# A change to a kernel

A Trainium2 kernel in Tile. Each change is traced through the code before it is run; then its result is given, and at the end why.

## The inputs

From the reference program:

~~~python
kernel_name = 'mk_decoder_preln_d2_seqx_r4_3b2358'
~~~

The reference program's inputs, by name, type and shape:

~~~text
x: float32 [16, 112, 512]
ctx_2048: float32 [16, 375, 512]
mask_BxSx4224_bf0: bool [16, 112, 1056]
L0_attn_weight_qkv: float32 [768, 512]
L0_attn_weight_proj: float32 [512, 512]
L0_xattn_ln_w: float32 [512]
L0_xattn_ln_b: float32 [512]
L0_xattn_wq: float32 [2048, 512]
L0_xattn_wq_scale: float32 []
L0_xattn_q_in_scale: float32 [512]
L0_xattn_wqx: float32 [2048, 512]
L0_xattn_wqx_scale: float32 []
L0_xattn_qx_in_scale: float32 [512]
L0_xattn_wk: float32 [1024, 512]
L0_xattn_wk_scale: float32 []
L0_xattn_k_in_scale: float32 [512]
L0_xattn_wv: float32 [1024, 512]
L0_xattn_wv_scale: float32 []
L0_xattn_v_in_scale: float32 [512]
L0_xattn_w_kv_x: float32 [2048, 512]
L0_xattn_qln_w: float32 [128]
L0_xattn_qln_b: float32 [128]
L0_xattn_kln_w: float32 [128]
L0_xattn_kln_b: float32 [128]
L0_xattn_qxln_w: float32 [128]
L0_xattn_qxln_b: float32 [128]
L0_xattn_kxln_w: float32 [128]
L0_xattn_kxln_b: float32 [128]
L0_xattn_wproj: float32 [512, 4096]
L0_xattn_proj_w_scale: float32 []
L0_xattn_proj_in_scale: float32 []
L0_xattn_proj_smooth: float32 [4096]
L0_ffn_gate_w: float32 [512, 8]
L0_ffn_w1: float32 [8, 512, 448]
L0_ffn_w2: float32 [8, 448, 512]
L0_ffn_w3: float32 [8, 512, 448]
L0_ffn_sw1: float32 [512, 448]
L0_ffn_sw2: float32 [448, 512]
L0_ffn_sw3: float32 [512, 448]
L0_ffn_expert_bias: float32 [8]
L1_attn_Wq: float32 [512, 512]
L1_attn_bq: float32 [512]
L1_attn_Wk: float32 [512, 512]
L1_attn_bk: float32 [512]
L1_attn_Wv: float32 [512, 512]
L1_attn_bv: float32 [512]
L1_attn_Wo: float32 [512, 512]
L1_attn_bo: float32 [512]
L1_xattn_wq: float32 [512, 512]
L1_xattn_wk: float32 [512, 512]
L1_xattn_wv: float32 [512, 512]
L1_xattn_wo: float32 [512, 512]
L1_ffn_W_up: float32 [2048, 512]
L1_ffn_W_gate: float32 [2048, 512]
L1_ffn_W_down: float32 [512, 2048]
~~~

## The kernel

This version passes the check below. Parts that the changes do not touch are left out, as marked.

~~~python
import math
from contextlib import ExitStack
import concourse.bass as bass
import concourse.tile as tile
from concourse import mybir
# ... lines 6 to 11 stand in the diff
AF = mybir.ActivationFunctionType
ALU = mybir.AluOpType
AX = mybir.AxisListType
PSUM = bass.MemoryType.PSUM
DRAM = bass.MemoryType.DRAM
P = 128
B, S, D = 16, 112, 512
SC = 375
CC = 125
NCH = 3
KC = D // P
GB = 4
NB = B // GB
NT = GB * S
E, HID = 8, 448
HC = 112
MW = 2 * KC * HID + 4 * D
MT = (2 * B * S + E * (P - 1)) // P
FQ = 4
SLOTS, SLOT = 4, 6144
NEG = -1.0e30
EPS = 1e-5
ROUND = 1.5 * 2.0**23
FP8_MAX = 448.0
V_LNW, V_LNB, V_INS, V_QLN, V_KLN, V_QXLN, V_KXLN, V_SMOOTH, V_BQ, V_BK, V_END = (
    0, 4, 8, 24, 26, 28, 30, 32, 64, 68, 72,
)
S_WQ, S_WK, S_WV, S_WQX, S_PIN, S_PW, S_END = 0, 1, 2, 3, 4, 5, 6
def bc(ap, shape):
    return ap.to_broadcast(shape)
class Ctx:
    pass
def chunks(slot, at, c, n, rows=P):
    return slot[:rows, at : at + c * n].rearrange("p (c n) -> p c n", c=c)
def row_stats(k, rows, t):
    nc, n = k.nc, len(rows)
    st = k.small.tile([t, n, 6], F32, tag="bn_st", name="bn_st")
    mv = k.small.tile([t, n, 2], F32, tag="bn_mv", name="bn_mv")
    rs = k.small.tile([t, n], F32, tag="bn_rs", name="bn_rs")
    for i, r in enumerate(rows):
        nc.vector.bn_stats(st[:, i, :], r)
        nc.vector.bn_aggr(mv[:, i, :], st[:, i, :])
    nc.scalar.activation(rs, mv[:, :, 1], AF.Sqrt, bias=k.eps[:t])
    nc.vector.reciprocal(rs, rs)
    return mv, rs
def normalize(k, dst, src, mv, rs, i):
    k.nc.vector.tensor_scalar(
        dst, src, mv[:, i, 0:1], rs[:, i : i + 1], ALU.subtract, ALU.mult
    )
def transposed(k, src, t):
    ps = k.psum.tile([P, KC, t], F32, tag="tr", name="ps_xt", bufs=2)
    for c in range(KC):
        k.nc.tensor.transpose(ps[:, c, :], src[:, c * P : (c + 1) * P], k.ident[:t, :t])
    return ps
def block_xt(k, wk, rows, t):
    nc = k.nc
    xt = wk.tile([P, KC, len(rows) * t], F32, tag="xt", name="xt", bufs=2)
    mv, rs = row_stats(k, rows, t)
    for i, r in enumerate(rows):
        xn = wk.tile([t, D], F32, tag="xn", name="xn", bufs=2)
        normalize(k, xn, r, mv, rs, i)
        nc.scalar.copy(xt[:, :, i * t : (i + 1) * t], transposed(k, xn, t))
    return xt
def softmax_rows(k, wk, ps, t, n, kk, scale, mask):
    nc = k.nc
    sc = wk.tile([t, n, kk], F32, tag="sm_s", name="sm_s", bufs=3)
    mx = k.small.tile([t, n], F32, tag="sm_m", name="sm_m")
    sm = k.small.tile([t, n], F32, tag="sm_d", name="sm_d")
    if mask is not None:
        nc.vector.scalar_tensor_tensor(
            sc, ps, scale, bc(mask.unsqueeze(1), [t, n, kk]), ALU.mult, ALU.add
        )
        src, scale = sc, 1.0
    else:
        src = ps
    nc.vector.tensor_reduce(mx, src, AX.X, ALU.max)
    nc.vector.tensor_tensor(sc, src, bc(mx.unsqueeze(2), [t, n, kk]), ALU.subtract)
    nc.scalar.activation(sc, sc, AF.Exp, scale=scale)
    nc.vector.tensor_reduce(sm, sc, AX.X, ALU.add)
    nc.vector.reciprocal(sm, sm)
    nc.gpsimd.tensor_tensor(sc, sc, bc(sm.unsqueeze(2), [t, n, kk]), ALU.mult)
    return sc
def narrow_heads(k, wk, xt, t, ng, qw, q_evac, kw, k_evac, v_of, scale, mask):
    nc, n = k.nc, ng * t
    at = wk.tile([P, KC, GB * t], F32, tag="at", name="at", bufs=2)
    for g in range(KC):
        qp = k.psum.tile([P, 512], F32, tag="mm", name="ps_q", bufs=3)
# ... lines 99 to 102 left out
        qt = wk.tile([P, GB * t], F32, tag="qt", name="qt", bufs=2)
        q_evac(qt[:, :n], qp[:, :n], g)
        kp = k.psum.tile([P, 512], F32, tag="mm", name="ps_k", bufs=3)
# ... lines 106 to 118 left out
            ps = k.psum.tile([t, 4, t], F32, tag="sc", name="ps_s", bufs=2)
            nc.tensor.matmul(ps, qt[:, tok], kd[:, :, tok], start=True, stop=True)
            pr = softmax_rows(k, wk, ps, t, 4, t, scale, mask)
            pt = k.psum.tile([t, 4, t], F32, tag="tr", name="ps_pt", bufs=2)
            for j in range(4):
                nc.tensor.transpose(pt[:, j, :], pr[:, j, :], k.ident[:t, :t])
            ptt = wk.tile([t, 4, t], F32, tag="ptt", name="ptt", bufs=2)
            nc.scalar.copy(ptt, pt)
            av = k.psum.tile([P, t], F32, tag="acc", name="ps_av", bufs=1)
# ... lines 128 to 134 left out
def out_rows(k, at, w, i, t, nk=KC):
    po = k.psum.tile([t, D], F32, tag="mm", name="ps_o", bufs=3)
# ... lines 137 to 147 left out
def stage_attn0(k):
    nc, slot = k.nc, k.slots["attn0", 0]
    wq = chunks(slot, 0, KC, 512)
    wkk = chunks(slot, 2048, KC, 128)
    wv = chunks(slot, 2560, KC, 128)
    wo = chunks(slot, 3072, KC, 512)
    with k.tc.tile_pool(name="s1", bufs=1) as wk:
# ... lines 155 to 171 left out
        rows = [k.x_rows[:, i, :] for i in range(total)]
        for i, row in enumerate(rows):
            nc.scalar.dma_start(out=row, in_=k.a["x_sb"][i * P : (i + 1) * P, :])
        for t0 in range(0, total, GB):
# ... lines 176 to 179 left out
                pv = k.psum.tile([P, P], F32, tag="mm", name="ps_v", bufs=3)
# ... lines 181 to 193 left out
            for i in range(ng):
                po = out_rows(k, at, wo, i, P)
                row = rows[t0 + i]
                nc.vector.tensor_tensor(row, row, po, ALU.add)
                nc.sync.dma_start(
                    out=k.x_dram[(t0 + i) * P : (t0 + i + 1) * P, :], in_=row
                )
    load_next(k)
def load_residual(k):
    rows = k.x_dram.rearrange("(s b) d -> b s d", b=B)
    for b in range(B):
        k.nc.sync.dma_start(out=k.x[:, b, :], in_=rows[b])
def to_fp8(k, y, m, t):
    nc = k.nc
    nc.vector.tensor_scalar(y, y, FP8_MAX, -FP8_MAX, ALU.min, ALU.max)
    nc.vector.tensor_scalar(m.bitcast(U16), y.bitcast(U16), 0x7F80, None, ALU.bitwise_and)
    nc.vector.tensor_scalar(m, m, 2.0**-6, 1.5 * 2.0**20, ALU.max, ALU.mult)
    nc.vector.tensor_tensor(t, y, m, ALU.add)
    nc.vector.tensor_tensor(t, t, m, ALU.subtract)
def head_norm(k, wk, x, t, n):
    nc = k.nc
    mean = k.small.tile([t, n], F32, tag=f"hn_m{n}", name="hn_m")
    var = k.small.tile([t, n], F32, tag=f"hn_v{n}", name="hn_v")
    sq = wk.tile([t, n, P], F32, tag="sq", name="sq", bufs=1)
    nc.vector.tensor_reduce(mean, x, AX.X, ALU.add)
    nc.vector.tensor_scalar(mean, mean, 1.0 / P, None, ALU.mult)
    nc.vector.tensor_tensor(x, x, bc(mean.unsqueeze(2), [t, n, P]), ALU.subtract)
    nc.scalar.activation(sq, x, AF.Square)
    nc.vector.tensor_reduce(var, sq, AX.X, ALU.add)
    nc.scalar.activation(var, var, AF.Sqrt, bias=k.eps[:t], scale=1.0 / P)
    nc.vector.reciprocal(var, var)
    nc.gpsimd.tensor_tensor(x, x, bc(var.unsqueeze(2), [t, n, P]), ALU.mult)
def scaled_shift(k, dst, src, at):
    k.nc.scalar.activation(
        dst, src, AF.Identity, bias=k.vec[:, at + 1 : at + 2], scale=k.vec[:, at : at + 1]
    )
def project_heads(k, wk, av, acc, wp, h0, first, last):
    nc = k.nc
    y = wk.tile([P, 4, S], BF16, tag="cat_y", name="cat_y", bufs=2)
    m = wk.tile([P, 4, S], BF16, tag="cat_m", name="cat_m", bufs=2)
    t = wk.tile([P, 4, S], F32, tag="cat_t", name="cat_t", bufs=2)
    nc.vector.tensor_tensor(
        y, av, bc(k.r_smooth[:, h0 : h0 + 4].unsqueeze(2), [P, 4, S]), ALU.mult
    )
    to_fp8(k, y, m, t)
    for h in range(4):
        nc.tensor.matmul(
            acc, t[:, h, :], wp[:, h, :], start=first and h == 0, stop=last and h == 3
        )
def add_scaled(k, b, acc):
# ... lines 244 to 331 stand in the diff
    nc.vector.tensor_reduce(mx, src, AX.X, ALU.max)
    nc.vector.tensor_scalar(mx, mx, -scale, None, ALU.mult)
    nc.scalar.activation(dst, src, AF.Exp, bias=mx, scale=scale, accum_out=sums)
def stage_fp8_cross(k):
    nc = k.nc
    slots = [k.slots["cross", q] for q in range(4)]
    scale = 1.0 / math.sqrt(P)
    with k.tc.tile_pool(name="s2b", bufs=1) as wk:
        for b in range(B):
            xq = wk.tile([P, KC, S], F32, tag="xq", name="xq", bufs=2)
# ... lines 342 to 344 left out
            acc = k.psum.tile([S, D], F32, tag="acc", name="ps_acc", bufs=1)
# ... lines 346 to 352 left out
                pq = k.psum.tile([S, 512], F32, tag="mm", name="ps_q", bufs=3)
# ... lines 354 to 360 left out
                    pkv = k.psum.tile([CC, 4, P], F32, tag="mm", name="ps_kv", bufs=3)
# ... lines 362 to 370 left out
                qt = wk.tile([P, 4, S], F32, tag="qt", name="qt", bufs=2)
                ps = k.psum.tile([P, 4, S], F32, tag="tr", name="ps_t", bufs=2)
# ... lines 373 to 375 left out
                kt = wk.tile([P, 2, SC], F32, tag="kt", name="kt", bufs=2)
                for g in range(2):
                    ps = k.psum.tile([P, NCH, CC], F32, tag="tr", name="ps_t", bufs=2)
# ... lines 379 to 386 left out
                    ps = k.psum.tile([S, SC], F32, tag="sc", name="ps_s", bufs=2)
                    nc.tensor.matmul(ps, qt[:, h, :], kt[:, h // 2, :], start=True, stop=True)
                    pr = wk.tile([S, SC], F32, tag="pr", name="pr", bufs=6)
# ... lines 390 to 396 left out
                ptt = wk.tile([CC, NCH, 4, S], F32, tag="ptt", name="ptt", bufs=1)
                for ch in range(NCH):
                    pt = k.psum.tile([CC, 4, S], F32, tag="tr", name="ps_pt", bufs=2)
# ... lines 400 to 404 left out
                av = k.psum.tile([P, 4, S], F32, tag="mm", name="ps_av", bufs=3)
# ... lines 406 to 420 left out
    bias = wk.tile([S, E], F32, tag="gbias", name="gbias")
    nc.sync.dma_start(out=bias, in_=k.a["gate_bias"].partition_broadcast(S))
    sh = [S, B, E]
# ... lines 424 to 431 left out
    ps = k.psum.tile(sh, F32, tag="acc", name="ps_g", bufs=1)
# ... lines 433 to 471 left out
    sh = [S, B, E]
# ... lines 473 to 481 left out
    within = k.psum.tile(sh, F32, tag="acc", name="ps_w", bufs=1)
# ... lines 483 to 485 left out
    per_b = k.psum.tile(sh, F32, tag="acc", name="ps_b", bufs=1)
    nc.tensor.matmul(per_b, ones, sel, start=True, stop=True)
    tot = new("g_tot", sh)
# ... lines 489 to 503 left out
    first = new("g_first", [S, E])
    nc.vector.tensor_tensor(first, end, nt, ALU.subtract)
    tiles = new("g_ti", [S, MT])
    nc.gpsimd.iota(
        tiles, pattern=[[1, MT]], base=0, channel_multiplier=0, allow_small_or_imprecise_dtypes=True
# ... lines 509 to 524 left out
    tab = k.psum.tile([P, 2, MT], F32, tag="acc", name="ps_tab", bufs=1)
    slots = []
# ... lines 527 to 537 left out
        slot = new(f"g_slot{i}", [S, B], I32)
        nc.vector.scalar_tensor_tensor(slot, t, float(P), pos, ALU.mult, ALU.add)
        slots.append(slot)
        what = new(f"g_what", [S, B, 2, MT])
        at = what[:, :, 0, :]
# ... lines 543 to 561 left out
    idx, weight = new("g_idx", [P, MT], I32), new("g_w", [P, MT])
# ... lines 563 to 569 left out
def moe_weights(slot):
    return (
        chunks(slot, 0, KC, HID), chunks(slot, KC * HID, KC, HID),
        chunks(slot, 2 * KC * HID, 4, D, HC),
    )
def shared_expert(k, wk, xt, g):
    nc = k.nc
    w1, w3, w2 = moe_weights(k.slots["shared", 0])
    tok = slice(g * NT, (g + 1) * NT)
    hs = []
    for f in range(4):
        cols = slice(f * HC, (f + 1) * HC)
        p1 = k.psum.tile([HC, NT], F32, tag="sc", name="ps_1", bufs=2)
        p3 = k.psum.tile([HC, NT], F32, tag="mm", name="ps_3", bufs=3)
        for pp, w in ((p1, w1), (p3, w3)):
            for c in range(KC):
                nc.tensor.matmul(pp, w[:, c, cols], xt[:, c, tok], start=c == 0, stop=c == 3)
        sl = wk.tile([P, NT], F32, tag="sl", name="sl", bufs=2)
# ... lines 588 to 591 left out
    for i in range(GB):
        b = g * GB + i
        po = k.psum.tile([S, D], F32, tag="mm", name="ps_o", bufs=3)
        for f in range(4):
            nc.tensor.matmul(
# ... lines 597 to 605 stand in the diff
    nc.scalar.copy(xt, transposed(k, xg, P))
    p1 = k.psum.tile([P, HID], F32, tag="sc", name="ps_1", bufs=2)
    p3 = k.psum.tile([P, HID], F32, tag="mm", name="ps_3", bufs=3)
    for pp, w in ((p1, w1), (p3, w3)):
        for c in range(KC):
            nc.tensor.matmul(pp, xt[:, c, :], w[:, c, :], start=c == 0, stop=c == 3)
    gate = weight[:, j : j + 1]
    sl = wk.tile([P, HID], F32, tag="sl", name="sl", bufs=2)
# ... lines 614 to 619 stand in the diff
    ht = wk.tile([HC, 4, P], F32, tag="ht", name="ht", bufs=2)
    nc.vector.tensor_copy(ht, ps)
    po = k.psum.tile([P, D], F32, tag="mm", name="ps_y", bufs=3)
# ... lines 623 to 629 stand in the diff
    with k.tc.tile_pool(name="s3", bufs=1) as wk:
        xt = wk.tile([P, KC, B * S], F32, tag="xts", name="xts")
        for g in range(NB):
            rows = [k.x[:, g * GB + i, :] for i in range(GB)]
            mv, rs = row_stats(k, rows, S)
            for i in range(GB):
                b = g * GB + i
                xn = wk.tile([P, D], F32, tag="row", name="xn", bufs=5)[:S]
# ... lines 638 to 641 left out
        idx, weight, slots, expert = routes(k, wk, hot, gate)
        for g in range(NB // 2):
            shared_expert(k, wk, xt, g)
        k.order = [n for n in range(SLOTS) if n != k.order[k.turn]]
        for j in range(MT):
            e = nc.sync.value_load(expert[:, j : j + 1], min_val=0, max_val=E - 1)
            slot = new_slot(k, "expert")
# ... lines 649 to 671 stand in the diff
        nc.gpsimd.memset(mask, 0.0)
        nc.gpsimd.affine_select(
            out=mask, in_=mask, pattern=[[-1, S]], compare_op=ALU.is_ge, fill=NEG,
            base=0, channel_multiplier=1,
        )
        rows = wk.tile([S, 2, D], F32, tag="rows", name="rows")
        nc.sync.dma_start(out=rows, in_=k.a["attn1_rows"].partition_broadcast(S))
        diagonals(k, wk, NT)
        def q_evac(dst, src, g):
            nc.vector.tensor_scalar(
                dst, src, k.vec[:, V_BQ + g : V_BQ + g + 1], root, ALU.add, ALU.mult
            )
        def k_evac(dst, src, g, j):
# ... lines 685 to 690 stand in the diff
                pv = out_rows(k, xt, wv, i, S)
                nc.vector.tensor_tensor(vn[:, i, :], pv, rows[:, 0, :], ALU.add)
            at = narrow_heads(
                k, wk, xt, S, GB,
# ... lines 695 to 699 left out
            for i in range(GB):
                b = g * GB + i
                po = out_rows(k, at, wo, i, S)
# ... lines 703 to 716 stand in the diff
            kt = wk.tile([P, KC, NT], F32, tag="kt", name="kt")
            for n, (dst, w) in enumerate(((qt, wq), (kt, wkk))):
                for f in range(KC):
                    pp = k.psum.tile([P, NT], F32, tag="mm", name="ps_p", bufs=3)
                    for c in range(KC):
                        nc.tensor.matmul(
                            pp, w[:, c, f * P : (f + 1) * P], xt[:, c, :],
# ... lines 724 to 734 stand in the diff
                nc.sync.dma_start(
                    out=cn, in_=k.a["ctx_2048"][b].rearrange("(a p) d -> p a d", p=CC)
                )
                vn = wk.tile([S, D], F32, tag="vn", name="vn", bufs=2)
                nc.scalar.copy(vn, out_rows(k, xt, wv, i, S))
                ps = k.psum.tile([S, SC + S], F32, tag="sc", name="ps_s", bufs=2)
# ... lines 741 to 748 left out
                pr = wk.tile([S, SC + S], F32, tag="pr", name="pr", bufs=2)
# ... lines 750 to 753 left out
                pt = k.psum.tile([CC, 4, S], F32, tag="tr", name="ps_pt", bufs=2)
# ... lines 755 to 759 left out
                ptt = wk.tile([CC, 4, S], F32, tag="ptt", name="ptt", bufs=2)
# ... lines 761 to 763 left out
                for f in range(KC):
# ... lines 765 to 769 left out
                    nc.tensor.matmul(
                        av[:, f, :], vn[:, cols], ptt[:S, NCH, :], start=False, stop=True
                    )
                at = wk.tile([P, KC, S], F32, tag="at", name="at", bufs=2)
# ... lines 774 to 855 stand in the diff
    at = 0
    for src in parts:
        n = src.shape[1]
        k.nc.sync.dma_start(out=slot[:, at : at + n], in_=src)
        at += n
# ... lines 861 to 871 stand in the diff
    stage_cross1, stage_ffn,
)
@with_exitstack
def program(ctx: ExitStack, tc: tile.TileContext, a, out):
# ... lines 876 to 880 left out
    k.wpool = ctx.enter_context(tc.tile_pool(name="weights", bufs=1))
    k.small = ctx.enter_context(tc.tile_pool(name="small", bufs=3))
    k.psum = ctx.enter_context(tc.tile_pool(name="psum", bufs=1, space=PSUM))
    dram = ctx.enter_context(tc.tile_pool(name="dram", bufs=1, space=DRAM))
# ... lines 885 to 890 stand in the diff
    k.eps = const.tile([P, 1], F32, tag="eps", name="eps")
    nc.gpsimd.memset(k.eps, EPS)
    k.vec = const.tile([P, V_END], F32, tag="vec", name="vec")
    nc.scalar.dma_start(out=k.vec, in_=a["vecs"])
# ... lines 895 to 897 left out
    nc.vector.reciprocal(k.r_ins, k.vec[:, V_INS : V_INS + 16])
    k.r_smooth = const.tile([P, 32], F32, tag="r_smooth", name="r_smooth")
    nc.vector.reciprocal(k.r_smooth, k.vec[:, V_SMOOTH : V_SMOOTH + 32])
    k.c_proj = const.tile([P, 1], F32, tag="c_proj", name="c_proj")
# ... lines 902 to 911 stand in the diff
    import numpy as np
    c = np.ascontiguousarray
    def kxm(w):
        n, kk = w.shape
        return w.T.reshape(kk // P, P, n).transpose(1, 0, 2)
    def pack(*parts):
        return np.concatenate([w.reshape(P, -1) for w in parts], axis=1)
# ... lines 919 to 922 left out
    def four(w, q):
        n = w.shape[0] // 4
        return w[n * q : n * (q + 1)]
# ... lines 926 to 941 left out
    got = {
# ... lines 943 to 947 left out
        "cross_w": np.stack([cross_w(q) for q in range(4)]),
        "ffn_w": np.stack([ffn_w(q) for q in range(FQ)]),
        "vecs": np.concatenate([v.reshape(-1, P).T for v in cols], axis=1),
        "scalars": np.stack([i[f"L0_xattn_{n}"].reshape(()) for n in scalars])[None],
# ... lines 952 to 960 stand in the diff
    w1, w2, w3, sw1, sw2, sw3 = (i[f"L0_ffn_{n}"] for n in ("w1", "w2", "w3", "sw1", "sw2", "sw3"))
    got["L0_ffn_gate_w"] = i["L0_ffn_gate_w"]
    got["shared_w"] = expert_w(sw1, sw3, sw2)[None]
    got["moe_w"] = np.stack([expert_w(w1[e], w3[e], w2[e]) for e in range(E)])
# ... lines 965 to 980 left out
~~~

## The check

Each version is built for the chip and then run in the instruction-level simulator with its race detector on. The run must end, and the outputs must be finite and agree with the reference within bounds. A version can fail by a data race, a semaphore race, a deadlock, NaN or inf, wrong values, a read of memory that it has not written, or a refusal by the build. The simulator fills memory that was never written with NaN and refuses most reads of bytes that still belong to an earlier tile. Tile gives a tile its slot at its first write; tiles of one tag take their slots in the order in which the code first writes them, while other ready work may be reordered; a deadlock over slots is found when the kernel is built. The race detector takes semaphore waits and drains, with what follows from them, as order. Queue order serves between TensorE's matmuls and transposes, except in the row-tile case below; on another engine it does not order a compute instruction's write after an earlier compute instruction's read, whatever the distance. It also counts as data races, when nothing orders them, two engines on one PSUM bank and 32-partition quadrant, reads included; two matmuls from different row tiles of one tiling mode into one bank and quadrant; and two Pool instructions in which different Q7 cores both read or both write the same 16 partitions, the cores being counted from each operand's start partition. A wait on an engine's compute instruction covers its earlier compute instructions. Most reads of SBUF or PSUM bytes last written under another tensor's name are refused, padding included.

## Change 1, to the kernel above

~~~diff
--- before.py
+++ after.py
@@ -6,6 +6,7 @@
 from concourse._compat import with_exitstack
 from concourse.masks import make_identity
 F32 = mybir.dt.float32
+F32R = mybir.dt.float32r
 BF16 = mybir.dt.bfloat16
 U16 = mybir.dt.uint16
 I32 = mybir.dt.int32
@@ -244,88 +245,211 @@
     k.nc.vector.scalar_tensor_tensor(
         k.x[:, b, :], acc, k.c_proj[:S], k.x[:, b, :], ALU.mult, ALU.add
     )
+def rsqrt(k, dst, src, scale, bias):
+    nc, n = k.nc, src.free_size()
+    nc.gpsimd.tensor_scalar(dst, src, scale, bias, ALU.mult, ALU.add)
+    nc.gpsimd.tensor_tensor(
+        dst, dst, bc(k.minus_half[: dst.shape[0]], [dst.shape[0], n]), ALU.pow
+    )
+def round_fp8(k, wk, y, dst, scale=None):
+    nc = k.nc
+    m = wk.tile([P, 4, S], BF16, tag="r8_m", name="r8_m", bufs=2)
+    t = wk.tile([P, 4, S], F32, tag="r8_t", name="r8_t", bufs=2)
+    nc.vector.tensor_scalar(y, y, FP8_MAX, -FP8_MAX, ALU.min, ALU.max)
+    nc.vector.tensor_scalar(m.bitcast(U16), y.bitcast(U16), 0x7F80, None, ALU.bitwise_and)
+    nc.vector.tensor_scalar(m, m, 2.0**-6, 1.5 * 2.0**20, ALU.max, ALU.mult)
+    nc.vector.tensor_tensor(t, y, m, ALU.add)
+    nc.gpsimd.tensor_tensor(dst, t, m, ALU.subtract)
+class SelfWeights:
+    PARTS = ((0, 512, 0), (2048, 256, 4), (3072, 256, 8), (4096, 512, None))
+    def __init__(self, k, q, wk=None):
+        homes = (3, 0) if q % 2 else (1, 2)
+        self.hi, self.lo = (new_slot(k, "self", F32R, n) for n in homes)
+        spare = None if wk else new_slot(k, "raw", F32, 3)
+        for n in range(3):
+            if wk:
+                raw = wk.tile([P, 2048], F32, tag="raw", name="raw", bufs=2)
+            else:
+                raw = spare[:, 2048 * n : 2048 * (n + 1)]
+            k.nc.sync.dma_start(out=raw, in_=k.a["self_w"][q][:, 2048 * n : 2048 * (n + 1)])
+            for at, width, scale in self.PARTS:
+                if at // 2048 == n:
+                    self.part(k, raw[:, at % 2048 : at % 2048 + 4 * width], at, width, scale)
+    def part(self, k, raw, at, width, scale):
+        nc = k.nc
+        w = raw.rearrange("p (c n) -> p c n", c=4)
+        for c in range(4):
+            col = k.c_proj if scale is None else k.w_cols[:, scale + c : scale + c + 1]
+            nc.scalar.activation(w[:, c], w[:, c], AF.Copy, scale=col)
+        if at < 3072:
+            heads = raw.rearrange("p (h d) -> p h d", d=P)
+            n = heads.shape[1]
+            mean = k.small.tile([P, n], F32, tag="w_mean", name="w_mean")
+            nc.vector.tensor_reduce(mean, heads, AX.X, ALU.add)
+            nc.vector.tensor_scalar(mean, mean, 1.0 / P, None, ALU.mult)
+            nc.vector.tensor_tensor(heads, heads, bc(mean.unsqueeze(2), [P, n, P]), ALU.subtract)
+        for c in range(4):
+            cols = slice(at + c * width, at + (c + 1) * width)
+            nc.scalar.copy(self.hi[:, cols], w[:, c])
+            nc.gpsimd.tensor_tensor(
+                self.lo[:, cols], w[:, c], self.hi[:, cols].bitcast(F32), ALU.subtract
+            )
+    def get(self, what):
+        at, width, _ = self.PARTS[what]
+        return [chunks(w, at, 4, width) for w in (self.hi, self.lo)]
+def two_parts(k, out, lhs, w, first=True, last=True):
+    n = w[0].shape[1]
+    for c in range(n):
+        for i in range(2):
+            k.nc.tensor.matmul(
+                out, lhs(c), w[i][:, c, :], start=first and c == 0 and i == 0,
+                stop=last and c == n - 1 and i == 1,
+            )
+def quantize(k, wk, b):
+    nc = k.nc
+    x = k.x[:, b, :]
+    st = k.small.tile([S, 6], F32, tag="qz_st", name="qz_st")
+    mv = k.small.tile([S, 2], F32, tag="qz_mv", name="qz_mv")
+    rs = k.small.tile([S, 1], F32, tag="qz_rs", name="qz_rs")
+    nc.vector.bn_stats(st, x)
+    nc.vector.bn_aggr(mv, st)
+    rsqrt(k, rs, mv[:, 1:2], 1.0 + EPS, EPS * EPS)
+    xn = wk.tile([S, D], F32, tag="xn", name="xn", bufs=2)
+    nc.vector.tensor_scalar(xn, x, mv[:, 0:1], rs, ALU.subtract, ALU.mult)
+    ps = transposed(k, xn, S)
+    xq = wk.tile([P, 3, KC, S], F32R, tag="xq", name="xq", bufs=2)
+    for v in range(4):
+        y = wk.tile([P, 4, S], BF16, tag="r8_y", name="r8_y", bufs=3)
+        for c in range(KC):
+            at = 4 * v + c
+            nc.scalar.activation(
+                y[:, c, :], ps[:, c, :], AF.Identity, bias=k.q_bias[:, at : at + 1],
+                scale=k.q_gain[:, at : at + 1],
+            )
+        if v < 3:
+            round_fp8(k, wk, y, xq[:, v])
+        else:
+            xqx = wk.tile([P, KC, S], F32, tag="xqx", name="xqx", bufs=1)
+            round_fp8(k, wk, y, xqx)
+            cols = k.vec[:, V_INS + 12 : V_INS + 16]
+            nc.gpsimd.tensor_tensor(xqx, xqx, bc(cols.unsqueeze(2), [P, KC, S]), ALU.mult)
+            nc.sync.dma_start(out=k.xqx_dram[b], in_=xqx)
+    nc.sync.dma_start(out=k.xq_dram[b], in_=xq.bitcast(F32))
+    return xq
+class SelfUnit:
+    def __init__(self, k, wk, q, b, w, xq):
+        self.k, self.wk, self.q, self.b, self.w, self.xq = k, wk, q, b, w, xq
+    def project(self):
+        k, wk, nc, xq = self.k, self.wk, self.k.nc, self.xq
+        pq = k.psum.tile([S, 4, P], F32, tag="mm", name="ps_q", bufs=3)
+        two_parts(k, pq, lambda c: xq[:, 0, c, :], self.w.get(0))
+        pkv = k.psum.tile([S, 4, P], F32, tag="mm", name="ps_kv", bufs=3)
+        for i in (1, 2):
+            two_parts(k, pkv[:, 2 * i - 2 : 2 * i, :], lambda c: xq[:, i, c, :], self.w.get(i))
+        self.v = wk.tile([S, 2, P], F32, tag="v", name="v", bufs=4)
+        sq = wk.tile([S, 6, P], F32, tag="sq", name="sq", bufs=1)
+        var = k.small.tile([S, 6], F32, tag="su_v", name="su_v")
+        self.qk = wk.tile([S, 6, P], F32, tag="qk", name="qk", bufs=2)
+        nc.scalar.activation(sq[:, :4], pq, AF.Square)
+        nc.vector.tensor_reduce(var[:, :4], sq[:, :4], AX.X, ALU.add)
+        nc.scalar.activation(sq[:, 4:], pkv[:, :2, :], AF.Square)
+        nc.vector.tensor_reduce(var[:, 4:], sq[:, 4:], AX.X, ALU.add)
+        rsqrt(k, var, var, 1.0 / P, EPS)
+        for at, n, ps in ((0, 4, pq), (4, 2, pkv[:, :2, :])):
+            nc.vector.tensor_tensor(
+                self.qk[:, at : at + n], ps, bc(var[:, at : at + n].unsqueeze(2), [S, n, P]),
+                ALU.mult,
+            )
+        nc.scalar.copy(self.v, pkv[:, 2:, :])
+    def transpose(self):
+        k, wk, nc = self.k, self.wk, self.k.nc
+        self.qt = wk.tile([P, 4, S], F32, tag="qt", name="qt", bufs=2)
+        self.kt = wk.tile([P, 2, S], F32, tag="kt", name="kt", bufs=2)
+        for dst, h0, n, at in ((self.qt, 0, 4, V_QLN), (self.kt, 4, 2, V_KLN)):
+            ps = k.psum.tile([P, n, S], F32, tag="tr", name="ps_t", bufs=2)
+            for h in range(n):
+                nc.tensor.transpose(ps[:, h, :], self.qk[:, h0 + h, :], k.ident[:S, :S])
+            scaled_shift(k, dst, ps, at)
+    def scores(self):
+        k, wk, nc = self.k, self.wk, self.k.nc
+        scale = 1.0 / math.sqrt(P)
+        ps = k.psum.tile([S, 4, S], F32, tag="sc", name="ps_s", bufs=2)
+        for h in range(4):
+            nc.tensor.matmul(
+                ps[:, h, :], self.qt[:, h, :], self.kt[:, h // 2, :], start=True, stop=True
+            )
+        mx = k.small.tile([S, 4], F32, tag="su_m", name="su_m")
+        sums = k.small.tile([S, 4], F32, tag="su_s", name="su_s")
+        self.pr = wk.tile([S, 4, S], F32, tag="pr", name="pr", bufs=3)
+        nc.vector.tensor_reduce(mx, ps, AX.X, ALU.max)
+        nc.vector.tensor_scalar(mx, mx, -scale, None, ALU.mult)
+        for h in range(4):
+            nc.scalar.activation(
+                self.pr[:, h, :], ps[:, h, :], AF.Exp, bias=mx[:, h : h + 1], scale=scale,
+                accum_out=sums[:, h : h + 1],
+            )
+        nc.vector.reciprocal(sums, sums)
+        nc.gpsimd.tensor_tensor(self.pr, self.pr, bc(sums.unsqueeze(2), [S, 4, S]), ALU.mult)
+    def transpose_probs(self):
+        k, wk, nc = self.k, self.wk, self.k.nc
+        ps = k.psum.tile([S, 4, S], F32, tag="tr", name="ps_pt", bufs=2)
+        for h in range(4):
+            nc.tensor.transpose(ps[:, h, :], self.pr[:, h, :], k.ident[:S, :S])
+        self.pt = wk.tile([S, 4, S], F32, tag="pt", name="pt", bufs=2)
+        nc.scalar.copy(self.pt, ps)
+    def values(self):
+        k, wk, nc = self.k, self.wk, self.k.nc
+        av = k.psum.tile([P, 4, S], F32, tag="sc", name="ps_av", bufs=2)
+        for g in range(2):
+            nc.tensor.matmul(
+                av[:, 2 * g : 2 * g + 2, :], self.v[:, g, :], self.pt[:, 2 * g : 2 * g + 2, :],
+                start=True, stop=True,
+            )
+        y = wk.tile([P, 4, S], BF16, tag="r8_y", name="r8_y", bufs=3)
+        smooth = k.r_smooth[:, 4 * self.q : 4 * self.q + 4]
+        nc.vector.tensor_tensor(y, av, bc(smooth.unsqueeze(2), [P, 4, S]), ALU.mult)
+        self.o = wk.tile([P, 4, S], F32R, tag="r8_o", name="r8_o", bufs=2)
+        round_fp8(k, wk, y, self.o)
+    def output(self):
+        k, nc = self.k, self.k.nc
+        acc = k.psum.tile([S, D], F32, tag="acc", name="ps_acc", bufs=1)
+        two_parts(k, acc, lambda h: self.o[:, h, :], self.w.get(3))
+        nc.vector.tensor_tensor(k.x[:, self.b, :], k.x[:, self.b, :], acc, ALU.add)
 def stage_fp8_self(k):
     nc = k.nc
-    slots = [k.slots["self", q] for q in range(4)]
     with k.tc.tile_pool(name="s2a", bufs=1) as wk:
-        for b in range(B):
-            z = k.x[:, b, :]
-            for i in range(2):
-                mv, rs = row_stats(k, [z], S)
-                xn = wk.tile([S, D], F32, tag=f"xn{i}", name=f"xn{i}", bufs=2)
-                normalize(k, xn, z, mv, rs, 0)
-                z = xn
-            ps = transposed(k, z, S)
-            ln = wk.tile([P, KC, S], F32, tag="ln", name="ln", bufs=2)
-            col = lambda at: bc(k.vec[:, at : at + KC].unsqueeze(2), [P, KC, S])
-            nc.vector.tensor_tensor(ln, ps, col(V_LNW), ALU.mult)
-            nc.vector.tensor_tensor(ln, ln, col(V_LNB), ALU.add)
-            sh = [P, 4, KC, S]
-            y = wk.tile(sh, BF16, tag="xq_y", name="xq_y")
-            m = wk.tile(sh, BF16, tag="xq_m", name="xq_m")
-            xq = wk.tile(sh, F32, tag="xq", name="xq", bufs=2)
-            by = lambda v: bc(v.rearrange("p (v c) -> p v c", v=4).unsqueeze(3), sh)
-            nc.vector.tensor_tensor(y, bc(ln.unsqueeze(1), sh), by(k.r_ins), ALU.mult)
-            to_fp8(k, y, m, xq)
-            nc.gpsimd.tensor_tensor(xq, xq, by(k.vec[:, V_INS : V_INS + 16]), ALU.mult)
-            nc.sync.dma_start(out=k.xqx_dram[b], in_=xq[:, 3])
-            acc = k.psum.tile([S, D], F32, tag="acc", name="ps_acc", bufs=1)
-            for q in range(4):
-                wq = chunks(slots[q], 0, KC, 512)
-                wkk = chunks(slots[q], 2048, KC, 256)
-                wv = chunks(slots[q], 3072, KC, 256)
-                wp = chunks(slots[q], 4096, KC, 512)
-                qk = wk.tile([S, 6, P], F32, tag="qk", name="qk", bufs=2)
-                v = wk.tile([S, 2, P], F32, tag="v", name="v", bufs=2)
-                pq = k.psum.tile([S, 512], F32, tag="mm", name="ps_q", bufs=3)
-                for c in range(KC):
-                    nc.tensor.matmul(pq, xq[:, 0, c, :], wq[:, c, :], start=c == 0, stop=c == 3)
-                nc.scalar.activation(
-                    qk[:, 0:4, :], pq.rearrange("p (h d) -> p h d", d=P), AF.Copy,
-                    scale=k.scal[:S, S_WQ : S_WQ + 1],
-                )
-                pkv = k.psum.tile([S, 4, P], F32, tag="mm", name="ps_kv", bufs=3)
-                for at, w in ((0, wkk), (2, wv)):
-                    for c in range(KC):
-                        nc.tensor.matmul(
-                            pkv[:, at : at + 2, :], xq[:, 1 + at // 2, c, :], w[:, c, :],
-                            start=c == 0, stop=c == 3,
-                        )
-                nc.scalar.activation(
-                    qk[:, 4:6, :], pkv[:, 0:2, :], AF.Copy, scale=k.scal[:S, S_WK : S_WK + 1]
-                )
-                nc.scalar.activation(
-                    v, pkv[:, 2:4, :], AF.Copy, scale=k.scal[:S, S_WV : S_WV + 1]
-                )
-                head_norm(k, wk, qk, S, 6)
-                qt = wk.tile([P, 4, S], F32, tag="qt", name="qt", bufs=2)
-                kt = wk.tile([P, 2, S], F32, tag="kt", name="kt", bufs=2)
-                for dst, h0, n, at in ((qt, 0, 4, V_QLN), (kt, 4, 2, V_KLN)):
-                    ps = k.psum.tile([P, n, S], F32, tag="tr", name="ps_t", bufs=2)
-                    for h in range(n):
-                        nc.tensor.transpose(ps[:, h, :], qk[:, h0 + h, :], k.ident[:S, :S])
-                    scaled_shift(k, dst, ps, at)
-                ps = k.psum.tile([S, 4, S], F32, tag="sc", name="ps_s", bufs=2)
-                for h in range(4):
-                    nc.tensor.matmul(
-                        ps[:, h, :], qt[:, h, :], kt[:, h // 2, :], start=True, stop=True
-                    )
-                pr = softmax_rows(k, wk, ps, S, 4, S, 1.0 / math.sqrt(P), None)
-                pt = k.psum.tile([S, 4, S], F32, tag="tr", name="ps_pt", bufs=2)
-                for h in range(4):
-                    nc.tensor.transpose(pt[:, h, :], pr[:, h, :], k.ident[:S, :S])
-                ptt = wk.tile([S, 4, S], F32, tag="ptt", name="ptt", bufs=2)
-                nc.scalar.copy(ptt, pt)
-                av = k.psum.tile([P, 4, S], F32, tag="mm", name="ps_av", bufs=3)
-                for g in range(2):
-                    nc.tensor.matmul(
-                        av[:, 2 * g : 2 * g + 2, :], v[:, g, :], ptt[:, 2 * g : 2 * g + 2, :],
-                        start=True, stop=True,
-                    )
-                project_heads(k, wk, av, acc, wp, 4 * q, q == 0, q == 3)
-                if b == B - 1:
+        units, w = [], k.self_w
+        for n in range(4 * B + 3):
+            q, b = divmod(n, B)
+            at = lambda i: units[n - i] if 0 <= n - i < 4 * B else None
+            if q < 4:
+                if b == 0 and q > 0:
+                    w = k.next_w
+                if q == 0:
+                    xq = quantize(k, wk, b)
+                else:
+                    xq = wk.tile([P, 3, KC, S], F32R, tag="xq", name="xq", bufs=2)
+                    nc.sync.dma_start(out=xq.bitcast(F32), in_=k.xq_dram[b])
+                units.append(SelfUnit(k, wk, q, b, w, xq))
+                units[n].project()
+            if at(1):
+                at(1).scores()
+            if at(2):
+                at(2).transpose_probs()
+            if at(3):
+                at(3).output()
+            if at(2):
+                at(2).values()
+            if at(0):
+                at(0).transpose()
+            if b == 3 and q < 4:
+                if q < 3:
+                    k.next_w = SelfWeights(k, q + 1, wk)
+                if q > 1:
                     load_next(k)
-            add_scaled(k, b, acc)
+                    load_next(k)
+    load_next(k)
+    load_next(k)
 def exp_rows(k, dst, src, scale, sums):
     nc, t = k.nc, dst.shape[0]
     mx = k.small.tile([t, 1], F32, tag="ex_m", name="ex_m", bufs=4)
@@ -597,9 +721,9 @@
                 po, hs[f][:HC, i * S : (i + 1) * S], w2[:, f, :], start=f == 0, stop=f == 3
             )
         nc.vector.tensor_tensor(k.x[:, b, :], k.x[:, b, :], po, ALU.add)
-def expert_tile(k, wk, j, slot, idx, weight):
-    nc = k.nc
-    w1, w3, w2 = moe_weights(slot)
+def expert_up(k, wk, j, slot, idx, weight):
+    nc = k.nc
+    w1, w3, _ = moe_weights(slot)
     xg = wk.tile([P, D], F32, tag="row", name="xg", bufs=5)
     gather(k, xg, k.xn_dram, idx[:, j : j + 1])
     xt = wk.tile([P, KC, P], F32, tag="xgt", name="xgt", bufs=2)
@@ -614,6 +738,10 @@
     h = wk.tile([P, HID], F32, tag="h", name="h", bufs=5)
     nc.scalar.activation(sl, p1, AF.Silu, scale=gate)
     nc.vector.scalar_tensor_tensor(h, p3, gate, sl, ALU.mult, ALU.mult)
+    return h
+def expert_down(k, wk, j, slot, h):
+    nc = k.nc
+    w2 = moe_weights(slot)[2]
     ps = k.psum.tile([HC, 4, P], F32, tag="tr", name="ps_ht", bufs=2)
     for f in range(4):
         nc.tensor.transpose(ps[:, f, :], h[:, f * HC : (f + 1) * HC], k.ident)
@@ -623,7 +751,7 @@
     for f in range(4):
         nc.tensor.matmul(po, ht[:, f, :], w2[:, f, :], start=f == 0, stop=f == 3)
     y = wk.tile([P, D], F32, tag="row", name="y", bufs=5)
-    nc.scalar.copy(y, po)
+    nc.vector.tensor_copy(y, po)
     nc.scalar.dma_start(out=k.y_dram[j * P : (j + 1) * P, :], in_=y)
 def stage_moe(k):
     nc = k.nc
@@ -649,23 +777,30 @@
             nc.sync.dma_start(
                 out=slot[:, : MW], in_=k.a["moe_w"][bass.ds(e, 1)].rearrange("o p n -> (o p) n")
             )
-            expert_tile(k, wk, j, slot, idx, weight)
+            now = (j, slot, expert_up(k, wk, j, slot, idx, weight))
+            if j > 0:
+                expert_down(k, wk, *then)
+            then = now
+        expert_down(k, wk, *then)
         for g in range(NB // 2, NB):
             shared_expert(k, wk, xt, g)
+        k.ternary.homes = [k.order[(k.turn + 1) % 3]]
+        k.ternary.homes += [n for n in range(SLOTS) if n not in k.order]
+        k.ternary.homes += [k.order[(k.turn + 2) % 3], k.order[k.turn]]
         for _ in range(3):
             load_next(k)
-        rest = [k.order[(k.turn + 1 + n) % 3] for n in range(3)]
-        k.order, k.turn = [n for n in range(SLOTS) if n not in rest] + rest, -1
         for b in range(B):
             for slot in slots:
                 y = wk.tile([P, D], F32, tag="row", name="yg", bufs=5)[:S]
                 gather(k, y, k.y_dram, slot[:, b : b + 1])
                 nc.vector.tensor_tensor(k.x[:, b, :], k.x[:, b, :], y, ALU.add)
-        load_next(k)
+def layer1_weights(k, first):
+    return [
+        chunks(k.slots["layer1", n // 3], 2048 * (n % 3), KC, D) for n in range(first, first + 4)
+    ]
 def stage_attn1(k):
     nc = k.nc
-    wq, wkk = (chunks(k.slots["attn1", 0], 2048 * i, KC, D) for i in range(2))
-    wv, wo = (chunks(k.slots["attn1", 1], 2048 * i, KC, D) for i in range(2))
+    wq, wkk, wv, wo = layer1_weights(k, 0)
     root = 1.0 / math.sqrt(math.sqrt(32.0))
     with k.tc.tile_pool(name="s4", bufs=1) as wk:
         mask = wk.tile([S, S], F32, tag="mask", name="mask")
@@ -685,6 +820,7 @@
             bias = k.vec[32 * j : 32 * j + 32, V_BK + g : V_BK + g + 1]
             nc.vector.tensor_scalar(dst, src, bias, root, ALU.add, ALU.mult)
         for g in range(NB):
+            k.ternary.add_up(g)
             xt = block_xt(k, wk, [k.x[:, g * GB + i, :] for i in range(GB)], S)
             vn = wk.tile([S, GB, D], F32, tag="vn", name="vn")
             for i in range(GB):
@@ -703,14 +839,13 @@
                 ob = wk.tile([S, D], F32, tag="ob", name="ob", bufs=2)
                 nc.vector.tensor_tensor(ob, po, rows[:, 1, :], ALU.add)
                 nc.gpsimd.tensor_tensor(k.x[:, b, :], k.x[:, b, :], ob, ALU.add)
-    load_next(k)
-    load_next(k)
 def stage_cross1(k):
     nc = k.nc
-    wq, wkk = (chunks(k.slots["cross1", 0], 2048 * i, KC, D) for i in range(2))
-    wv, wo = (chunks(k.slots["cross1", 1], 2048 * i, KC, D) for i in range(2))
+    wq, wkk, wv, wo = layer1_weights(k, 4)
     scale = 1.0 / math.sqrt(D)
     with k.tc.tile_pool(name="s5", bufs=1) as wk:
+        k.ternary.scales(wk)
+        todo = [(q, m) for q in (0, 1) for m in range(3)]
         for g in range(NB):
             xt = block_xt(k, wk, [k.x[:, g * GB + i, :] for i in range(GB)], S)
             qt = wk.tile([P, KC, NT], F32, tag="qt", name="qt")
@@ -724,11 +859,11 @@
                             start=c == 0, stop=c == 3,
                         )
                     (nc.vector.tensor_copy if n else nc.scalar.copy)(dst[:, f, :], pp)
-            if g == NB - 1:
-                load_next(k)
             for i in range(GB):
                 b = g * GB + i
                 tok = slice(i * S, (i + 1) * S)
+                if todo and b % 2:
+                    k.ternary.load(wk, *todo.pop(0), k.slots["layer1", 2][:, 4096:])
                 ct = wk.tile([P, KC, SC], F32, tag="ct", name="ct", bufs=2)
                 nc.sync.dma_start(out=ct, in_=k.a["ctx_t"][b])
                 cn = wk.tile([CC, NCH, D], F32, tag="cn", name="cn", bufs=2)
@@ -774,82 +909,119 @@
                 nc.scalar.copy(at, av)
                 po = out_rows(k, at, wo, 0, S)
                 nc.vector.tensor_tensor(k.x[:, b, :], k.x[:, b, :], po, ALU.add)
-    load_next(k)
-def stage_ffn(k):
-    nc = k.nc
-    slots = [k.slots["ffn", q] for q in range(FQ)]
-    with k.tc.tile_pool(name="s6", bufs=1) as wk:
-        sums = wk.tile([P, 3, FQ], F32, tag="sums", name="sums")
-        for q in range(FQ):
-            nc.vector.tensor_reduce(
-                sums[:, :, q], slots[q].rearrange("p (m n) -> p m n", m=3), AX.X, ALU.add,
-                apply_absolute_value=True,
-            )
-        tot = wk.tile([P, 3], F32, tag="tot", name="tot")
-        nc.vector.tensor_reduce(tot, sums, AX.X, ALU.add)
+class Ternary:
+    def __init__(self, k, pool):
+        self.k, self.slots = k, {}
+        self.sums = pool.tile([P, 3, FQ], F32, tag="t_sums", name="t_sums")
+        self.s = pool.tile([P, 3], F32, tag="t_s", name="t_s")
+        self.half = pool.tile([P, 2, 3], F32, tag="t_half", name="t_half")
+    def part(self, q, m):
+        return self.k.a["ffn_w"][q][:, 2048 * m : 2048 * (m + 1)]
+    def add_up(self, q):
+        nc = self.k.nc
+        slot = new_slot(self.k, "sum", F32, self.homes[1])
+        for m in range(3):
+            w = slot[:, 2048 * m : 2048 * (m + 1)]
+            nc.sync.dma_start(out=w, in_=self.part(q, m))
+            nc.scalar.activation(w, w, AF.Abs, accum_out=self.sums[:, m, q : q + 1])
+    def scales(self, wk):
+        nc = self.k.nc
+        tot = wk.tile([P, 3], F32, tag="t_tot", name="t_tot")
+        nc.vector.tensor_reduce(tot, self.sums, AX.X, ALU.add)
         ones = wk.tile([P, P], F32, tag="ones", name="ones")
         nc.gpsimd.memset(ones, 1.0)
-        pt = k.psum.tile([P, 3], F32, tag="acc", name="ps_tot", bufs=1)
+        pt = self.k.psum.tile([P, 3], F32, tag="acc", name="ps_tot", bufs=1)
         nc.tensor.matmul(pt, ones, tot, start=True, stop=True)
-        sc = wk.tile([P, 3], F32, tag="scale", name="scale")
-        rc = wk.tile([P, 3], F32, tag="rscale", name="rscale")
-        nc.vector.tensor_scalar(sc, pt, 1.0 / (4 * D * D), 1e-8, ALU.mult, ALU.add)
-        nc.vector.reciprocal(rc, sc)
-        def ternary(q, m):
-            w = slots[q][:, 2048 * m : 2048 * (m + 1)]
-            t = wk.tile([P, 2048], F32, tag="tern", name="tern", bufs=2)
-            nc.vector.tensor_scalar(t, w, rc[:, m : m + 1], ROUND, ALU.mult, ALU.add)
-            nc.vector.tensor_scalar(t, t, ROUND, 1.0, ALU.subtract, ALU.min)
-            nc.vector.tensor_scalar(t, t, -1.0, sc[:, m : m + 1], ALU.max, ALU.mult)
-            nc.gpsimd.tensor_tensor(t, t, w, ALU.subtract)
-            nc.gpsimd.tensor_tensor(w, w, t, ALU.add)
+        nc.vector.tensor_scalar(self.s, pt, 1.0 / (4 * D * D), 1e-8, ALU.mult, ALU.add)
+        for i, f in enumerate((0.5, -0.5)):
+            nc.vector.tensor_scalar(self.half[:, i], self.s, f, None, ALU.mult)
+    def load(self, wk, q, m, w):
+        nc = self.k.nc
+        if m == 0:
+            self.slots[q] = new_slot(self.k, "ffn", F32R, self.homes[q])
+        nc.sync.dma_start(out=w, in_=self.part(q, m))
+        neg = wk.tile([P, 2048], BF16, tag="neg", name="neg", bufs=1)
+        nc.vector.tensor_scalar(neg, w, self.half[:, 1, m : m + 1], None, ALU.is_lt)
+        nc.vector.scalar_tensor_tensor(
+            self.slots[q][:, 2048 * m : 2048 * (m + 1)], w, self.half[:, 0, m : m + 1], neg,
+            ALU.is_gt, ALU.subtract,
+        )
+def halves(k, hi, lo, x):
+    k.nc.scalar.copy(hi, x)
+    k.nc.vector.tensor_tensor(lo, x, hi.bitcast(F32), ALU.subtract)
+def stage_ffn(k):
+    nc, t = k.nc, k.ternary
+    with k.tc.tile_pool(name="s6", bufs=1) as wk:
+        todo = [(q, m) for q in (2, 3) for m in range(3)]
         for g in range(NB):
-            xt = block_xt(k, wk, [k.x[:, g * GB + i, :] for i in range(GB)], S)
-            hs = []
-            for q in range(FQ):
-                if g == 0:
-                    ternary(q, 0)
-                    ternary(q, 1)
-                wu = chunks(slots[q], 0, KC, 512)
-                wg = chunks(slots[q], 2048, KC, 512)
-                h = wk.tile([P, 4, NT], F32, tag="h", name="h", bufs=5)
-                for f in range(4):
-                    cols = slice(f * P, (f + 1) * P)
-                    pu = k.psum.tile([P, NT], F32, tag="sc", name="ps_u", bufs=2)
-                    pg = k.psum.tile([P, NT], F32, tag="tr", name="ps_g", bufs=2)
-                    for pp, w in ((pu, wu), (pg, wg)):
-                        for c in range(KC):
+            rows = [k.x[:, g * GB + i, :] for i in range(GB)]
+            xt = wk.tile([P, 2, KC, NT], F32R, tag="xt", name="xt", bufs=2)
+            mv, rs = row_stats(k, rows, S)
+            for i, r in enumerate(rows):
+                xn = wk.tile([S, D], F32, tag="xn", name="xn", bufs=2)
+                normalize(k, xn, r, mv, rs, i)
+                ps = k.psum.tile([P, KC, S], F32, tag="sc", name="ps_xt", bufs=2)
+                for c in range(KC):
+                    nc.tensor.transpose(ps[:, c, :], xn[:, c * P : (c + 1) * P], k.ident[:S, :S])
+                tok = slice(i * S, (i + 1) * S)
+                halves(k, xt[:, 0, :, tok], xt[:, 1, :, tok], ps)
+            out = [
+                k.psum.tile([S, D], F32, tag="mm" if i < 3 else "acc", name="ps_o", bufs=3 if i < 3 else 1)
+                for i in range(GB)
+            ]
+            def down(n, h):
+                q, f = divmod(n, 4)
+                wd = chunks(t.slots[q], 4096, 4, D)
+                for i in range(GB):
+                    for part in range(2):
+                        nc.tensor.matmul(
+                            out[i], h[:, part, i * S : (i + 1) * S], wd[:, f, :],
+                            start=n == 0 and part == 0, stop=n == 4 * FQ - 1 and part == 1,
+                        )
+            for n in range(4 * FQ):
+                q, f = divmod(n, 4)
+                if todo and f == 0:
+                    for m in range(3):
+                        w = wk.tile([P, 2048], F32, tag="tern", name="tern", bufs=2)
+                        t.load(wk, *todo.pop(0), w)
+                cols = slice(f * P, (f + 1) * P)
+                pu = k.psum.tile([P, NT], F32, tag="sc", name="ps_u", bufs=2)
+                pg = k.psum.tile([P, NT], F32, tag="tr", name="ps_g", bufs=2)
+                for m, pp in enumerate((pu, pg)):
+                    w = chunks(t.slots[q], 2048 * m, KC, 512)
+                    for c in range(KC):
+                        for part in range(2):
                             nc.tensor.matmul(
-                                pp, w[:, c, cols], xt[:, c, :], start=c == 0, stop=c == 3
+                                pp, w[:, c, cols], xt[:, part, c, :],
+                                start=c == 0 and part == 0, stop=c == 3 and part == 1,
                             )
-                    sl = wk.tile([P, NT], F32, tag="sl", name="sl", bufs=2)
-                    nc.scalar.activation(sl, pu, AF.Silu)
-                    nc.vector.tensor_tensor(h[:, f, :], sl, pg, ALU.mult)
-                hs.append(h)
-            if g == 0:
-                for q in range(FQ):
-                    ternary(q, 2)
+                sl = wk.tile([P, NT], F32, tag="sl", name="sl", bufs=2)
+                nc.scalar.activation(sl, pu, AF.Silu, scale=t.s[:, 0:1])
+                hf = wk.tile([P, NT], F32, tag="hf", name="hf", bufs=2)
+                nc.vector.scalar_tensor_tensor(hf, pg, t.s[:, 1:2], sl, ALU.mult, ALU.mult)
+                h = wk.tile([P, 2, NT], F32R, tag="h", name="h", bufs=3)
+                halves(k, h[:, 0], h[:, 1], hf)
+                if n > 0:
+                    down(n - 1, then)
+                then = h
+            down(n, then)
             for i in range(GB):
                 b = g * GB + i
-                po = k.psum.tile([S, D], F32, tag="mm", name="ps_o", bufs=3)
-                for q in range(FQ):
-                    wd = chunks(slots[q], 4096, 4, D)
-                    for f in range(4):
-                        nc.tensor.matmul(
-                            po, hs[q][:, f, i * S : (i + 1) * S], wd[:, f, :],
-                            start=q == 0 and f == 0, stop=q == FQ - 1 and f == 3,
-                        )
                 xo = wk.tile([S, D], F32, tag="xo", name="xo", bufs=2)
-                nc.vector.tensor_tensor(xo, po, k.x[:, b, :], ALU.add)
+                nc.vector.scalar_tensor_tensor(
+                    xo, out[i], t.s[:S, 2:3], k.x[:, b, :], ALU.mult, ALU.add
+                )
                 nc.sync.dma_start(out=k.out[b], in_=xo)
-def new_slot(k, what):
-    k.turn = (k.turn + 1) % len(k.order)
-    return k.wpool.tile([P, SLOT], F32, tag=f"slot{k.order[k.turn]}", name=f"w_{what}")
+def new_slot(k, what, dt=F32, n=None):
+    if n is None:
+        k.turn = (k.turn + 1) % len(k.order)
+        n = k.order[k.turn]
+    return k.wpool.tile([P, SLOT], dt, tag=f"slot{n}", name=f"w_{what}")
 def load_next(k):
     if not k.loads:
         return
     what, i = k.loads.pop(0)
-    w = k.a[f"{what}_w"][i]
+    w = k.a["layer1_2_w"] if (what, i) == ("layer1", 2) else k.a[f"{what}_w"][i]
     n = w.shape[-1]
     parts = [w[:, at : min(at + 2048, n)] for at in range(0, n, 2048)]
     slot = new_slot(k, what)
@@ -861,11 +1033,9 @@
     k.slots[what, i] = slot
 LOADS = (
     [("attn0", 0)]
-    + [("self", q) for q in range(4)]
     + [("cross", q) for q in range(4)]
     + [("shared", 0)]
-    + [(what, i) for what in ("attn1", "cross1") for i in range(2)]
-    + [("ffn", q) for q in range(FQ)]
+    + [("layer1", i) for i in range(3)]
 )
 STAGES = (
     stage_attn0, load_residual, stage_fp8_self, stage_fp8_cross, stage_moe, stage_attn1,
@@ -885,6 +1055,7 @@
     k.x_dram = dram.tile([B * S, D], F32, tag="x_dram", name="x_dram")
     k.xn_dram = dram.tile([B * S, D], F32, tag="xn_dram", name="xn_dram")
     k.y_dram = dram.tile([MT * P, D], F32, tag="y_dram", name="y_dram")
+    k.xq_dram = dram.tile([B, P, 3, KC, S], F32, tag="xq_dram", name="xq_dram")
     k.xqx_dram = dram.tile([B, P, KC, S], F32, tag="xqx_dram", name="xqx_dram")
     k.ident = const.tile([P, P], F32, tag="ident", name="ident")
     make_identity(nc, k.ident)
@@ -902,10 +1073,24 @@
     nc.vector.tensor_tensor(
         k.c_proj, k.scal[:, S_PIN : S_PIN + 1], k.scal[:, S_PW : S_PW + 1], ALU.mult
     )
+    k.ternary = Ternary(k, const)
     k.x_rows = const.tile([P, B, D], F32, tag="x", name="x")
     k.x = k.x_rows[:S]
-    for _ in range(SLOTS):
-        load_next(k)
+    k.minus_half = const.tile([P, 1], F32, tag="mhalf", name="mhalf")
+    nc.gpsimd.memset(k.minus_half, -0.5)
+    k.q_gain, k.q_bias, k.w_cols = (
+        const.tile([P, 16], F32, tag=n, name=n) for n in ("q_gain", "q_bias", "w_cols")
+    )
+    four = lambda v: v.rearrange("p (v c) -> p v c", v=4)
+    for dst, at in ((k.q_gain, V_LNW), (k.q_bias, V_LNB)):
+        row = bc(k.vec[:, at : at + KC].unsqueeze(1), [P, 4, KC])
+        nc.vector.tensor_tensor(four(dst), four(k.r_ins), row, ALU.mult)
+    nc.vector.tensor_tensor(
+        four(k.w_cols), four(k.vec[:, V_INS : V_INS + 16]),
+        bc(k.scal[:, S_WQ : S_WQ + 4].unsqueeze(2), [P, 4, KC]), ALU.mult,
+    )
+    load_next(k)
+    k.self_w = SelfWeights(k, 0)
     for stage in STAGES:
         stage(k)
 def laid_out(i):
@@ -952,9 +1137,10 @@
         "gate_bias": i["L0_ffn_expert_bias"][None],
         "attn1_rows": np.stack([i["L1_attn_bv"], i["L1_attn_bo"]])[None],
     }
-    for what, names in (("attn1", "Wq Wk Wv Wo"), ("cross1", "wq wk wv wo")):
-        w = [kxm(i[f"L1_{what.replace('cross', 'xattn')[:-1]}_{n}"]) for n in names.split()]
-        got[f"{what}_w"] = np.stack([pack(*w[:2]), pack(*w[2:])])
+    names = [f"attn_W{n}" for n in "qkvo"] + [f"xattn_w{n}" for n in "qkvo"]
+    w = [kxm(i[f"L1_{n}"]) for n in names]
+    got["layer1_w"] = np.stack([pack(*w[3 * n : 3 * n + 3]) for n in range(2)])
+    got["layer1_2_w"] = pack(*w[6:])
     def expert_w(w1, w3, w2):
         w2 = np.pad(w2.reshape(4, HC, D).transpose(1, 0, 2), ((0, P - HC), (0, 0), (0, 0)))
         return pack(kxm(w1.T), kxm(w3.T), w2)
~~~

### Trace

1. The diff in order.
 - Header: adds `F32R`.
 - Self stage: adds `rsqrt`, `round_fp8`, `SelfWeights` (tags `slot0` to `slot3`, pool tag `raw`), `two_parts`, `quantize` (`xq`, `r8_*`, `k.xq_dram`, `k.xqx_dram`) and `SelfUnit` (PSUM tags `mm`, `tr`, `sc`, `acc`). `stage_fp8_self` becomes a pipeline of 4*16+3 = 67 trips, with `load_next` calls at its end.
 - MoE: splits `expert_tile` into up and down, and sets `k.ternary.homes`.
 - Layer 1: `layer1_weights` takes three slots; `add_up`, `scales` and `load` take over the ternary work; `stage_ffn` is rewritten on F32R halves.
 - `new_slot` takes `dt` and `n`; `LOADS` loses the self, attn1, cross1 and ffn entries and gains three `layer1`.
 - `program`: new constants; four initial loads become one `load_next` plus `SelfWeights(k, 0)`.
 - `laid_out`: new `layer1_w` and `layer1_2_w`.

2. New constants. `k.q_gain` and `k.q_bias` are 16 columns, written through `[P, 4, 4]` views from `r_ins` and `vec`, both written earlier in `program`. `k.w_cols` reads `k.scal[:, S_WQ : S_WQ + 4]`; `c_proj` also indexes `k.scal`, at other columns. `k.minus_half` is memset before its first read. Each new name has its writer ahead of its reader.

3. Operands. Pool's `tensor_tensor` in `round_fp8` reads `t` and `m`, both SBUF. `rsqrt` takes `mv` or `var`, also SBUF, so Pool touches no PSUM. `quantize` reads PSUM on ScalarE only. `lo` subtracts `hi.bitcast(F32)` from SBUF. In `project`, `pkv` is [S, 4, 128] fp32, 2048 bytes, one bank; the two groups for i = 1 and 2 fall on disjoint columns 0-255 and 256-511, one after the other. The second group's `start` clears the bits of the first, but nothing is added to the first afterwards, so its data stands. The groups close cleanly.

4. Pipeline indices. Trip n makes unit n, then scores for n-1, `transpose_probs` for n-2, output for n-3, values for n-2 and transpose for n. Trip 0: only unit 0. Trip 3: output(0) after values(0) in trip 2. Trip 66: q = 4, b = 2, `at(3)` is unit 63, the last. Every `self.qt`, `self.pr`, `self.pt` and `self.o` is set before it is read. `self.v` has four buffers and lives from trip n to n+2. The last trips need no new `xq`.

5. Which slot does each self weight set take? `homes = (3, 0) if q % 2 else (1, 2)`. q = 0: slots 1 and 2, with `spare` raw in slot 3, all in `program`. q = 1: slots 3 and 0, made at n = 3. q = 2: slots 1 and 2, made at n = 19. q = 3: slots 3 and 0, made at n = 35. Are earlier sets done? Set 0 is last read by output(15) at n = 18, before n = 19. Set 1 is last read by output(31) at n = 34, before n = 35. Among the self sets the alternation holds.

6. Which slots do the turning loads take in between? `new_slot` with `n` given leaves `k.turn` alone. `program` calls `load_next` once, popping `("attn0", 0)`. `stage_attn0` still ends in an untouched
 `    load_next(k)`
 before `def load_residual(k):`. The first entry then left is `("cross", 0)`, since the diff removed `[("self", q) for q in range(4)]` from `LOADS`. So cross 0 takes the second slot of `k.order`, written in code before any unit of `stage_fp8_self`. The lines that set the first `k.order` are left out; with ascending order it is slot 1.

7. Does that block set 0? On slot 1 the code order of first writes is: `hi` of q = 0, cross 0, then `hi` of q = 2, each tag having one buffer. Cross 0 must wait until `hi` of q = 0 is released, after unit 15's output. That alone is only a delayed load, as other work may pass it. Then `hi` of q = 2 must wait for the release of cross 0.

8. When is cross 0 released? Its readers are in `stage_fp8_cross`, `slots = [k.slots["cross", q] for q in range(4)]`, over all b to 15. Could those run early, as `xqx_dram` is filled during q = 0? Their PSUM outputs `ps_q` and `ps_kv` use tag `mm`, as the self units' `ps_q` and `ps_kv` do. Tiles of one tag are first written in code order, so the cross tiles come after those of units 32 to 63. Unit 32's `project` reads `self.w.get(0)` of q = 2, which needs slot 1. The cycle is: set 2 waits for cross 0's release, that release waits for the cross matmuls, and these come behind units that need set 2. Nothing printed breaks it.

9. Does the unseen initial order matter? If the second entry were 2, `lo` of q = 2 would stand behind cross 0. If it were 3 or 0, `hi` or `lo` of q = 1 would, and unit 16 closes the same cycle. Every one of the four slots is written by a later self set after `stage_attn0`, so each order gives the loop.

10. Other loads. At n = 35 and n = 51, `q > 1` issues two each, and two follow the stage. Those at n = 35 come after the last self set is created, so they only wait for readers; they add no further cycle among self sets. The call at the end of `stage_attn0` is the one out of place.

11. Remaining places, briefly. `expert_down` for j-1 after `expert_up` for j holds two expert slots of a three-slot order, which leaves room. `stage_ffn` holds four accumulators, three `mm` and one `acc`, with `sc` and `tr` for the rest: 3+1+2+2 = 8 banks. `halves` reads PSUM on ScalarE and VectorE, the second after `hi`, which orders them. `layer1` index 2 holds 4096 columns, and the scratch view from 4096 on is 2048 wide.

12. Weighing. The slot cycle of steps 6 to 9 depends on no timing and holds for every schedule, and such a deadlock is found when the kernel is built. No operand refusal was established before it. The forecast is that the build stops on a deadlock over the weight slots, between cross 0 and a later self set.

Verdict before the run: it deadlocks (chance of passing: 5 in 100).

### Result

The version deadlocked.

~~~text
DeadlockException: Deadlock detected!
Tile raw_5280 (needed by I-5281, InstDMACopy from kernel.py::274) is waiting for a slot of tag 'raw' (without tag= or offset=, a tile's tag is its name) of pool 's2a' (bufs=2); all of that tag's slots are held by raw_5232, raw_5250.
Tile w_self_5230 (needed by I-5242, InstTensorCopy from kernel.py::293) is waiting for a slot of tag 'slot1' of pool 'weights' (bufs=1); all of that tag's slots are held by w_cross_2209.
Tile xq_6680 (needed by I-6681, InstDMACopy from kernel.py::432) is waiting for a slot of tag 'xq' (without tag= or offset=, a tile's tag is its name) of pool 's2a' (bufs=2); all of that tag's slots are held by xq_6482, xq_6581.
If the tiles on a line above must be live at the same time, raise bufs= for their tag or give some of them another tag.
  line 1163, in kernel: with tile.TileContext(nc) as tc:
~~~

## Trying a fix

Steps 6 to 8 found it: `w_cross_2209` is the load ending `stage_attn0`; `w_self_5230` is set 2's `hi`, waiting on `slot1`. Waits on `raw_5280` and `xq_6680` follow. A repair loads cross weights after all self sets, with four calls there, likely leaving `shared` last before MoE.

~~~diff
--- before.py
+++ after.py
@@ -200,5 +200,4 @@
                     out=k.x_dram[(t0 + i) * P : (t0 + i + 1) * P, :], in_=row
                 )
-    load_next(k)
 def load_residual(k):
     rows = k.x_dram.rearrange("(s b) d -> b s d", b=B)
@@ -446,5 +445,5 @@
                 if q < 3:
                     k.next_w = SelfWeights(k, q + 1, wk)
-                if q > 1:
+                if q > 2:
                     load_next(k)
                     load_next(k)
~~~

No cross tile precedes a self set now. Trip 51 loads cross 0 and 1 behind set 2, the stage end loads 2 and 3 behind set 3. Six calls would have run past `shared` into `layer1`, whose slots the experts reuse. That count rests on one left-out call, likely in `stage_fp8_cross`, which the old version's turn over `shared` needs. The new fp32r work and the rewritten later stages have not yet been reached by a run. Chance of passing: 77 in 100.

The patched version passed the check.

The run confirms that the patched version builds and passes in the simulator; it was not run on a chip. The first hunk removes the reported fault: with it, every cross load stands after the last self set in the code. The second hunk only sets how many entries the stage pops. It gives up the early load of cross 0 and the two loads at trip 35. No run tested either hunk alone, so the need for `if q > 2:` is recounted, not proven. The total before MoE rests partly on a left-out call.

## Why change 1 failed

The rule that decides is in the check's text: a tile gets its slot at its first write, and tiles of one tag are first written in code order. Before the change the self weights stood in `LOADS` ahead of the cross weights, so one turning order served both, and the call ending `stage_attn0` popped a self entry. `homes` took the self sets out of that order and left the call in place.

On a chip. The build stops while the instructions are being ordered, so no program exists and nothing reaches a chip.

The trace in hindsight. The forecast was right, by the real cause. Steps 6 to 8 decided it, and step 5's trips 3, 19 and 35 for new sets and 18 and 34 for last outputs hold. Step 6 rested on left-out lines for the first `k.order`; the message's slot settles that, so step 9's other orders were not needed. The `mm` link of step 8 is not named in the message, but follows from the tag rule.

Step 10 was right that the call in `stage_attn0` is out of place, but wrong that it is the only one. Six calls in the stage pop more than the four cross entries, and the patched version makes four. For the same reason step 11 was too quick to find room for the expert slots, as shared or layer1 weights popped early would likely hold some of them (not run). The trace named no second fault.

To carry over. When entries are removed from a load list and their tiles get fixed slots instead, follow every unchanged load call to see what it now pops, count the calls of each stage against the entries left, and check that no later pinned tile on that slot is needed before the popped tile's readers can run.
